# A change to a kernel

A Trainium2 kernel in raw Bass. Each change is traced through the code before it is run; then its result is given, and at the end why.

## The inputs

From the reference program:

~~~python
kernel_name = 'mk_gnn_preln_d2_gnn_r8_c13c04'
~~~

The reference program's inputs, by name, type and shape:

~~~text
x: float32 [6250, 160]
src: int32 [106250]
dst: int32 [106250]
edge_attr_16: float32 [106250, 16]
edge_attr_4: float32 [106250, 4]
edge_attr_8: float32 [106250, 8]
L0_gnn_W1_s: float32 [64, 64]
L0_gnn_W1_v: float32 [32, 32]
L0_gnn_fc_w1: float32 [8, 64]
L0_gnn_fc_b1: float32 [64]
L0_gnn_fc_w2: float32 [64, 192]
L0_gnn_fc_b2: float32 [192]
L0_gnn_W2_s: float32 [96, 96]
L0_gnn_W2_v: float32 [96, 32]
L0_gnn_Wsc_s: float32 [64, 96]
L0_gnn_Wsc_v: float32 [32, 32]
L1_gnn_gamma_s: float32 [64]
L1_gnn_beta_s: float32 [64]
L1_gnn_gamma_v: float32 [32]
L1_gnn_Ws_src: float32 [64, 64]
L1_gnn_Wv_src: float32 [32, 32]
L1_gnn_Ws_dst: float32 [64, 64]
L1_gnn_Wv_dst: float32 [32, 32]
L1_gnn_W_rbf: float32 [16, 224]
L1_gnn_W_alpha: float32 [96, 64]
L1_gnn_alpha_dot: float32 [1, 4, 16]
L1_gnn_Ws_val: float32 [96, 64]
L1_gnn_Wv_val: float32 [128, 32]
L1_gnn_Wg: float32 [64, 32]
L1_gnn_w2_ss: float32 [64]
L1_gnn_w2_sv: float32 [64]
L1_gnn_w2_vs: float32 [32]
L1_gnn_w2_vv0: float32 [32]
L1_gnn_w2_vv1: float32 [32]
L1_gnn_Ws_vlin: float32 [96, 64]
L1_gnn_Wv_vlin: float32 [128, 32]
L1_gnn_Wps: float32 [64, 64]
L1_gnn_Wpv: float32 [32, 32]
~~~

## The kernel

This version passes the check below. Parts that the changes do not touch are left out, as marked.

~~~python
from contextlib import ExitStack
import numpy as np
import concourse.bass as bass
from concourse import mybir
F32 = mybir.dt.float32
I32 = mybir.dt.int32
ALU = mybir.AluOpType
ACT = mybir.ActivationFunctionType
AX = mybir.AxisListType.X
P = 128
N = 6250
E = 106250
S0, V0 = 64, 32
D = S0 + 3 * V0
NB0, HID, WN0 = 8, 64, 2 * S0 + 2 * V0
NB1, WN1 = 16, 2 * S0 + 3 * V0
HEADS, AS, AV = 4, 16, 8
LANES = 4
GE = P * LANES
GROUPS = -(-E // GE)
# ... lines 21 to 27 left out
QW = 352
# ... lines 29 to 33 left out
def sweep(eng, n, step, lag=0, first=None, last=0, unroll=2):
    first = first or unroll
    end = n - last - (n - last) % unroll
    for g in range(first):
        step(g - g % unroll, g % unroll)
    with eng.Fori(first, end - unroll + 1, unroll) as i:
        for par in range(unroll):
            step(i, par)
    for g in range(end, n + lag):
        step(g - g % unroll, g % unroll)
def back(i, par, lag, unroll=2):
    q = (par - lag) % unroll
    return i + (par - lag - q), q
def live(i, par, n):
    return not isinstance(i, int) or 0 <= i + par < n
def landed(i, par, slots, n):
    return i * (16 * n // slots) + (par // slots + 1) * 16 * n
def left(i, par, slots, n):
    return i * (16 * n // slots) + par // slots * 16 * n
def uses(i, n):
    return i * (8 * n) + 16 * n
def wait(eng, sem, val):
    if not isinstance(val, int) or val > 0:
        eng.wait_ge(sem, val)
def bc(ap, shape):
    return ap.to_broadcast(shape)
class Kernel:
    def __init__(self, nc, ctx, a):
        self.nc, self.ctx, self.a = nc, ctx, a
        self.psum = ctx.enter_context(nc.psum_tensor("psum", [P, 8 * 512], F32))
# ... lines 64 to 66 left out
        self.table_src = dram("table_src", [NP, D])
        self.table_dst = dram("table_dst", [NP, D])
# ... lines 69 to 74 left out
        sb = self.sb
        self.ident = sb("ident", [P, P])
# ... lines 77 to 82 left out
    def bank(self, i, n=1):
        return self.psum[:, 512 * i:512 * (i + n)]
    def wait(self, eng, sem, val):
        wait(eng, sem, val)
        if not isinstance(val, int):
            eng.sem_inc(self.s_begin[eng.engine], 1)
    def sb(self, name, shape, dt=F32, ctx=None):
        return (ctx or self.ctx).enter_context(self.nc.sbuf_tensor(name, shape, dt))
    def sem(self, name):
        return self.ctx.enter_context(self.nc.semaphore(name))
class Chain:
    def __init__(self, eng, sem):
        self.eng, self.sem, self.n = eng, sem, 0
# ... lines 96 to 102 left out
        sb = lambda name, shape, dt=F32: k.sb(name, shape, dt, ctx)
# ... lines 104 to 164 left out
    n, done, r = w.shape[0], 0, 0
# ... lines 166 to 173 left out
def node_phase(k, layer):
    nc, a, W = k.nc, k.a, WINDOWS
    L = f"n{layer}_"
    cols = 352 if layer == 0 else 320
    with ExitStack() as ctx:
        sb = lambda name, shape, dt=F32: k.sb(L + name, shape, dt, ctx)
# ... lines 180 to 189 left out
        s_load, s_zero, s_chain = k.sem(L + "load"), k.sem(L + "zero"), k.sem(L + "chain")
# ... lines 191 to 193 left out
        s_store = [k.sem(L + f"store{q}") for q in range(2)]
        turn_ps = [k.bank(0), k.bank(1)]
# ... lines 196 to 198 left out
        with nc.Block() as block:
# ... lines 200 to 233 left out
            def _(pool):
                pool.memset(wt[:, :, :], 0.0).then_inc(s_zero, 1)
                pool.wait_ge(s_ready, 1)
                def copy(i, par):
                    k.wait(pool, s_turn, i + (par - 1))
                    pool.tensor_copy(stage[:, par, :], feat[:, i + par, :] if isinstance(i, int) else
                                     feat[:, bass.ds(i + par, 1), :]).then_inc(s_stage, 1)
                sweep(pool, W, copy)
            @block.tensor
            def _(pe):
                def turn(i, par):
                    pe.wait_ge(s_stage, i + (par + 1))
                    wait(pe, s_turned, (i + (par - 1)) * 2)
                    pe.transpose(turn_ps[par][:, 0:P], stage[:, par, 0:P], k.ident[:, :])
                    pe.transpose(turn_ps[par][0:D - P, P:2 * P], stage[:, par, P:D], k.ident[:, :]).then_inc(s_turn, 1)
# ... lines 249 to 254 left out
                def step(i, par):
                    if live(i, par, W):
                        turn(i, par)
                    j, q = back(i, par, 1)
                    if live(j, q, W):
                        product(j, q)
# ... lines 261 to 263 left out
            def _(act):
# ... lines 265 to 267 left out
                def evacuate(i, par):
                    act.wait_ge(s_turn, i + (par + 1))
                    wait(act, s_prod, i + (par - 1))
                    act.copy(turned[:, par, 0:P], turn_ps[par][:, 0:P]).then_inc(s_turned, 1)
                    act.copy(turned[0:D - P, par, P:2 * P], turn_ps[par][0:D - P, P:2 * P]).then_inc(s_turned, 1)
                sweep(act, W, evacuate)
            @block.vector
            def _(dve):
# ... lines 276 to 287 left out
                def scale_of(x, scratch, lo, hi, inv_n, turn):
                    link(dve.tensor_tensor(scratch[:, :, lo:hi], x[:, :, lo:hi], x[:, :, lo:hi], ALU.mult))
                    link(dve.tensor_reduce(rstd, scratch[:, :, lo:hi], AX, ALU.add))
                    dve.tensor_scalar(stat[:, 2, :], rstd, inv_n, EPS, ALU.mult, ALU.add).then_inc(s_std_in, 1)
                    dve.wait_ge(s_std_out, turn)
                    link(dve.reciprocal(rstd, stat[:, 3, :]))
                if layer == 0:
                    dve.wait_ge(s_load, 16)
# ... lines 296 to 300 left out
                else:
# ... lines 302 to 305 left out
                    dve.wait_ge(s_load, 48)
# ... lines 307 to 327 left out
                def emit(i, par):
                    dve.wait_ge(s_prod, i + (par + 1))
                    wait(dve, s_store[par], i * (8 * n_store))
# ... lines 331 to 337 left out
def layer0_update(k):
    nc, a, W = k.nc, k.a, WINDOWS
    with ExitStack() as ctx:
        sb = lambda name, shape, dt=F32: k.sb("u_" + name, shape, dt, ctx)
# ... lines 342 to 349 left out
        turn_ps = [k.bank(0), k.bank(1)]
# ... lines 351 to 357 left out
        with nc.Block() as block:
# ... lines 359 to 371 left out
            def _(pe):
                def turn(i, par):
                    pe.wait_ge(s_sums[par], uses(i, 1))
                    wait(pe, s_turned, i + (par - 1))
                    for c in range(4):
                        m = min(P, AGG0 - c * P)
                        ins = pe.transpose(turn_ps[par][0:m, c * P:(c + 1) * P], sums[:, par, c * P:c * P + m], k.ident[:, :])
                    ins.then_inc(s_turn, 1)
                def product(i, par):
                    pe.wait_ge(s_turned, i + (par + 1))
                    wait(pe, s_out, i + (par - 1))
                    for c in range(4):
                        m = min(P, AGG0 - c * P)
                        ins = pe.matmul(prod_ps[par][:, 0:192], turned[0:m, par, c * P:(c + 1) * P], wt[0:m, c, :],
                                        start=(c == 0), stop=(c == 3))
                    ins.then_inc(s_prod, 1)
                def step(i, par):
                    if live(i, par, W):
                        turn(i, par)
                    j, q = back(i, par, 1)
                    if live(j, q, W):
                        product(j, q)
# ... lines 394 to 396 left out
            def _(act):
                def evacuate(i, par):
                    act.wait_ge(s_turn, i + (par + 1))
                    wait(act, s_prod, i + (par - 1))
                    act.copy(turned[:, par, 0:384], turn_ps[par][:, 0:384])
                    act.copy(turned[0:AGG0 - 384, par, 384:512], turn_ps[par][0:AGG0 - 384, 384:512]).then_inc(s_turned, 1)
# ... lines 403 to 406 left out
            def _(dve):
# ... lines 408 to 417 left out
                def add(i, par):
                    dve.wait_ge(s_prod, i + (par + 1))
                    j = bass.ds(i + par, 1)
                    dve.tensor_tensor(k.selfc[:, j, :], k.selfc[:, j, :],
                                      prod_ps[par][:, 0:192].rearrange("p (a n) -> p a n", a=1), ALU.add).then_inc(s_out, 1)
# ... lines 423 to 430 left out
def edges0(k):
    nc, a = k.nc, k.a
    U = 4
    with ExitStack() as ctx:
        sb = lambda name, shape, dt=F32: k.sb("e0_" + name, shape, dt, ctx)
        fc1, b1 = sb("fc1", [NB0, HID]), sb("b1", [HID, 1])
        fc2 = sb("fc2", [HID + 1, WN0])
        idx, dst = sb("idx", [P, U, LANES], I32), sb("dst", [P, U, LANES], I32)
# ... lines 439 to 446 left out
        msg = sb("msg", [P, 2, LANES, AGG0])
        acc = sb("acc", [P, 2, AGG0])
        names = ["weights", "ones", "hid", "hidS", "wps", "vec", "agg", "acc", "x0", "far"]
        s_weights, s_ones, s_hid, s_hidS, s_wps, s_vec, s_agg, s_acc, s_x0, s_far = [k.sem("e0_" + n) for n in names]
        s_load = [k.sem(f"e0_load{q}") for q in range(U)]
# ... lines 452 to 454 left out
        w_ps = [k.bank(q, 2).rearrange("p (l n) -> p l n", l=LANES) for q in (1, 3)]
# ... lines 456 to 458 left out
        with nc.Block() as block:
            @block.sync
            def _(sp):
# ... lines 462 to 465 left out
                def load(i, par):
                    g = sp.value_load(k.step_group[0:1, bass.ds(i + par, 1)], min_val=0, max_val=GROUPS - 1)
                    k.wait(sp, s_gather[par], left(i, par, U, 4))
                    k.wait(sp, s_vec, (i + (par - U + 1)) * NV)
                    k.wait(sp, s_far, (i + (par - U + 1)) * NF)
                    k.wait(sp, s_hid, i + (par - U + 1))
                    for t, name in ((idx, "src_g"), (dst, "dst_g"), (sh, "ea6_g")):
                        out = t[:, par, :, :].rearrange("p l c -> p (l c)") if name == "ea6_g" else t[:, par, :]
                        sp.dma_start(out, a[name][bass.ds(g * P, P), :]).then_inc(s_load[par], 16)
                    sp.dma_start(embed[:, par, :], a["ea8_g"][bass.ds(g * NB0, NB0), :]).then_inc(s_load[par], 16)
# ... lines 476 to 479 left out
                def step(i, par):
                    if live(i, par, STEPS):
                        load(i, par)
                    j, q = back(i, par, 5, U)
                    if live(j, q, STEPS):
                        flush(j, q)
# ... lines 486 to 489 left out
            def _(pool):
                pool.memset(hid[HID:HID + 1, :, :], 1.0).then_inc(s_ones, 1)
                def gather(i, par):
                    k.wait(pool, s_load[par], landed(i, par, U, 4))
                    k.wait(pool, s_vec, (i + (par - U + 1)) * NV)
# ... lines 495 to 502 left out
            def _(pe):
                def hidden(i, par):
                    pe.wait_ge(s_load[par], landed(i, par, U, 4))
                    wait(pe, s_hidS, i + par)
                    pe.matmul(hid_ps[0:HID, :], fc1[:, :], embed[:, par, :], start=True, stop=True).then_inc(s_hid, 1)
                def weights(i, par):
                    pe.wait_ge(s_hidS, i + (par + 1))
                    wait(pe, s_vec, (i + (par - 1)) * NV)
                    for lane in range(LANES):
                        ins = pe.matmul(w_ps[par % 2][:, lane, 0:WN0], hid[:, par % 2, lane * P:(lane + 1) * P], fc2[:, :],
                                        start=True, stop=True)
                    ins.then_inc(s_wps, 1)
                def sums(i, par):
                    pe.wait_ge(s_vec, (i + (par + 1)) * NV)
                    pe.wait_ge(s_far, (i + (par + 1)) * NF)
                    wait(pe, s_acc, i + (par - 1))
                    for lane in range(LANES):
                        ins = pe.matmul(agg_ps[par % 2][:, 0:AGG0], sel[:, par % 2, lane, :], msg[:, par % 2, lane, :],
                                        start=(lane == 0), stop=(lane == LANES - 1))
                    ins.then_inc(s_agg, 1)
                def step(i, par):
                    if live(i, par, STEPS):
                        hidden(i, par)
                    j, q = back(i, par, 1, U)
                    if live(j, q, STEPS):
                        weights(j, q)
                    j, q = back(i, par, 3, U)
                    if live(j, q, STEPS):
                        sums(j, q)
# ... lines 532 to 535 left out
            def _(act):
# ... lines 537 to 541 left out
                def times_y0(i, par):
                    act.wait_ge(s_load[par], landed(i, par, U, 4))
                    act.wait_ge(s_gather[par], landed(i, par, U, 4))
                    wait(act, s_vec, (i + (par - 1)) * NV)
                    for lane in range(LANES):
                        act.mul(x0[:, par % 2, lane, :], xg[:, par, lane, :], sh[:, par, lane, 0:1]).then_inc(s_x0, 1)
                def far_lanes(i, par):
                    act.wait_ge(s_vec, (i + par) * NV + 2)
# ... lines 550 to 554 left out
                def step(i, par):
                    j, q = back(i, par, 2, U)
                    if live(j, q, STEPS):
                        times_y0(j, q)
                    j, q = back(i, par, 3, U)
                    if live(j, q, STEPS):
                        far_lanes(j, q)
                    if live(i, par, STEPS):
                        silu(i, par)
                sweep(act, STEPS, step, 3, unroll=U)
            @block.vector
            def _(dve):
                def messages(i, par):
                    done = Count(dve, s_vec, i + par, NV)
                    t = par % 2
                    dve.wait_ge(s_load[par], landed(i, par, U, 4))
                    dve.wait_ge(s_gather[par], landed(i, par, U, 4))
# ... lines 572 to 595 left out
                def step(i, par):
                    if live(i, par, STEPS):
                        messages(i, par)
                    j, q = back(i, par, 2, U)
                    if live(j, q, STEPS):
                        add_sums(j, q)
                sweep(dve, STEPS, step, 2, unroll=U)
def accumulate(k, dve, s_agg, s_acc, s_flush, acc, agg_ps, width):
    def add_sums(i, par):
        t = par % 2
        dve.wait_ge(s_agg, i + (par + 1))
        wait(dve, s_flush[t], left(i, par, 2, 1))
# ... lines 608 to 610 left out
        else:
            dve.scalar_tensor_tensor(acc[:, t, :], acc[:, 1 - t, :], k.step_keep[:, bass.ds(i + par, 1)],
                                     agg_ps[t][:, 0:width], ALU.mult, ALU.add).then_inc(s_acc, 1)
    return add_sums
class Count:
    def __init__(self, eng, sem, item, per):
        self.eng, self.sem, self.item, self.per, self.n = eng, sem, item, per, 0
    def __call__(self, ins):
        self.n += 1
        assert self.n <= self.per
        ins.then_inc(self.sem, 1)
    def at(self, n):
        self.eng.wait_ge(self.sem, self.item * self.per + n)
    def last(self):
# ... lines 625 to 631 stand in the diff
        ws_val, ws_val_t, wg = sb("ws_val", [96, S0]), sb("ws_val_t", [S0, 96]), sb("wg", [S0, V0])
        adot = sb("adot", [P, HEADS * AS])
        w1a, w1b, w1c = sb("w1a", [96, 164]), sb("w1b", [P, P]), sb("w1c", [P, P])
        w2a, w2b, w2c = sb("w2a", [96, D]), sb("w2b", [P, 192]), sb("w2c", [P, 192])
        c2a, c2b, c2c = sb("c2a", [96, 1]), sb("c2b", [P, 1]), sb("c2c", [P, 1])
# ... lines 637 to 643 stand in the diff
        cross_a, cross_b = [sb(f"cross_a{q}", [P, LANES, 96]) for q in range(2)], [sb(f"cross_b{q}", [P, LANES, 96]) for q in range(2)]
        dot2, dot = [sb(f"dot2{q}", [P, LANES, V0]) for q in range(2)], sb("dot", [P, LANES, V0])
        q1, q2 = sb("q1", [P, 2, LANES, QW]), sb("q2", [P, 2, LANES, QW])
        t1, t2 = sb("t1", [P, 3, GE]), sb("t2", [P, 3, GE])
        gate = sb("gate", [P, 2, LANES, V0])
        absa, lin = sb("absa", [P, 2, LANES, HEADS * AS]), sb("lin", [P, 2, LANES, HEADS])
        w_lin = sb("w_lin", [96, HEADS * AS])
        headsum = sb("headsum", [P, LANES, HEADS])
# ... lines 652 to 672 stand in the diff
        Wsv, Wvv, Wvs, Wvl = a["L1_gnn_Ws_val"], a["L1_gnn_Wv_val"], a["L1_gnn_Ws_vlin"], a["L1_gnn_Wv_vlin"]
        col = lambda name: a["L1_gnn_" + name].rearrange("(n a) -> n a", a=1)
        def head_cols(ap, lo, n):
            return ap[:, 0:D].rearrange("p (h n) -> p h n", h=HEADS)[:, :, lo:lo + n]
        def weight_loads():
            by_head = lambda w, n: w.rearrange("p (h n) -> p h n", h=HEADS)
            yield w_rbf[:, :], a["L1_gnn_W_rbf"]
            yield ws_val[:, :], Wsv
# ... lines 681 to 687 stand in the diff
            yield w1c[0:32, 64:96], Wvv[S0:96, :]
            for c in range(3):
                yield w1c[32 + 32 * c:64 + 32 * c, 32 * c:32 * c + 32], Wvv[96:P, :]
            yield head_cols(w2a[:, :], 0, AS), by_head(Wvs, AS)
            yield w2b[0:S0, D:192], Wvl[0:S0, :]
            for c in range(2):
                yield head_cols(w2b[64 + 32 * c:96 + 32 * c, :], AS + AV * c, AV), by_head(Wvl[S0:96, :], AV)
            yield head_cols(w2c[0:32, :], AS + 2 * AV, AV), by_head(Wvl[S0:96, :], AV)
# ... lines 696 to 706 left out
        with nc.Block() as block:
            @block.sync
            def _(sp):
                sp.wait_ge(s_zero, 5)
                n = 0
                for t, w in weight_loads():
                    sp.dma_start(t, w).then_inc(s_weights, 16)
                    n += 16
# ... lines 715 to 721 stand in the diff
                    k.wait(sp, s_sy0, (g - U + 1) * LANES)
                    sp.dma_start(idx_s[:, par, :], a["src_g"][bass.ds(g * P, P), :]).then_inc(s_load[par], 16)
                    sp.dma_start(idx_d[:, par, :], a["dst_g"][bass.ds(g * P, P), :]).then_inc(s_load[par], 16)
                    sp.dma_start(y[:, par, :, :].rearrange("p l c -> p (l c)"),
                                 a["ea6_g"][bass.ds(g * P, P), :]).then_inc(s_load[par], 16)
# ... lines 727 to 737 stand in the diff
                    j, q = back(i, par, 4, U)
# ... lines 739 to 767 stand in the diff
                    j, q = back(i, par, 1, U)
                    if live(j, q, GROUPS):
                        destinations(j, q)
                sweep(pool, GROUPS, step, 1, unroll=U)
# ... lines 772 to 778 stand in the diff
                def radial(i, par):
                    pe.wait_ge(s_load[par], landed(i, par, U, 4))
                    wait(pe, s_tp1, (i + par) * K1)
                    for lane in range(LANES):
# ... lines 783 to 820 stand in the diff
                    wait(pe, s_copied, g)
                    for lane in range(LANES):
                        e = slice(lane * P, (lane + 1) * P)
                        pe.matmul(out_ps[:, lane, 0:192], t2[:, 1, e], w2b[:, :], start=True, stop=False)
                        pe.matmul(out_ps[:, lane, 0:D], t2[0:96, 0, e], w2a[:, :], start=False, stop=False,
                                  skip_group_check=True)
# ... lines 827 to 856 stand in the diff
                    wait(act, s_turn2, (g - 1) * 3)
# ... lines 858 to 865 stand in the diff
                def vectors_y0(i, par):
                    g, t = i + par, par % 2
                    act.wait_ge(s_mid, g * KM + GATED)
# ... lines 869 to 907 stand in the diff
                    r = slice(32 + 32 * c, 64 + 32 * c)
                    link(dve.tensor_scalar(w1c[r, :], w1c[r, :], 1.0 / R2, None, ALU.mult))
                    link(dve.tensor_scalar(c2c[r, :], c2c[r, :], 1.0 / R2, None, ALU.mult))
# ... lines 911 to 917 left out
                three = lambda ap: bc(one(ap), [P, LANES, 3, V0])
                ys = lambda t, lo, n: bc(t[:, :, lo:lo + n].rearrange("p l (c a) -> p l c a", a=1), [P, LANES, n, V0])
                def products(done, v, y, h):
                    a, b = cross_a[h], cross_b[h]
                    done(dve.tensor_tensor(two(a[:, :, 0:64]), two(v[:, :, 32:96]), ys(y, 3, 2), ALU.mult))
                    done(dve.tensor_tensor(one(a[:, :, 64:96]), one(v[:, :, 0:32]), ys(y, 5, 1), ALU.mult))
                    done(dve.tensor_tensor(one(b[:, :, 0:32]), one(v[:, :, 64:96]), ys(y, 2, 1), ALU.mult))
                    done(dve.tensor_tensor(two(b[:, :, 32:96]), two(v[:, :, 0:64]), ys(y, 3, 2), ALU.mult))
                    done(dve.tensor_tensor(vy[h][:, :, :, :], comp(v), ys(y, 1, 3), ALU.mult))
# ... lines 927 to 935 stand in the diff
                    done(dve.tensor_tensor(cross_a[0][:, :, :], cross_a[0][:, :, :], cross_b[0][:, :, :], ALU.subtract))
                    wait(dve, s_turn1, (g - 1) * 3)
                    dve.wait_ge(s_w, g + 1)
                    done.at(5)
                    done(dve.tensor_tensor(dot2[0][:, :, :], vy[0][:, :, 0, :], vy[0][:, :, 1, :], ALU.add))
# ... lines 941 to 944 left out
                    dve.wait_ge(s_msg0, (g + 1) * LANES)
                    done(dve.tensor_tensor(q[:, :, 0:S0], w[:, :, 0:S0], msg0[:, t, :, 0:S0], ALU.mult))
                    done.at(9)
                    done(dve.tensor_tensor(q[:, :, S0:96], w[:, :, 160:192], dot[:, :, :], ALU.mult))
                    done(dve.tensor_tensor(comp(q[:, :, 160:256]), three(w[:, :, 128:160]), comp(msg0[:, t, :, S0:D]), ALU.mult))
                    assert done.n == K1, done.n
                def middle(i, par):
                    g, t = i + par, par % 2
# ... lines 953 to 958 stand in the diff
                    done(dve.tensor_tensor(weighed[:, :, :], absa[:, t],
                                           bc(adot[:, :].rearrange("p (a n) -> p a n", a=1), [P, LANES, HEADS * AS]), ALU.mult))
                    done(dve.tensor_copy(y_late[:, t], yy[:, :, 1:4]))
                    done.at(1)
                    done(dve.tensor_tensor(comp(v), sxy[:, :, :, :], comp(vec_ps[:, :, 0:96]), ALU.add))
                    assert done.n == READ
                    done.at(2)
                    done(dve.tensor_reduce(headsum[:, :, :], weighed[:, :, :].rearrange("p l (h s) -> p l h s", h=HEADS),
                                           AX, ALU.add))
# ... lines 968 to 976 stand in the diff
                    done(dve.tensor_tensor(q[:, :, 256:352], cross_a[1][:, :, :], cross_b[1][:, :, :], ALU.subtract))
                    done.at(12)
                    done(dve.tensor_tensor(dot2[1][:, :, :], vy[1][:, :, 0, :], vy[1][:, :, 1, :], ALU.add))
                    done.at(14)
                    done(dve.tensor_tensor(q[:, :, S0:96], dot2[1][:, :, :], vy[1][:, :, 2, :], ALU.add))
                    assert done.n == KM, done.n
                def post(i, par):
                    g, t = i + par, par % 2
                    done = Count(dve, s_post, g, KP)
# ... lines 986 to 1006 stand in the diff
    with ExitStack() as ctx:
        sb = lambda name, shape, dt=F32: k.sb("sm_" + name, shape, dt, ctx)
        lg, run, top = sb("lg", [P, CH, HEADS]), sb("run", [P, CH, HEADS]), sb("top", [P, CH, HEADS])
# ... lines 1010 to 1016 left out
        s_load, s_chain, s_pe, s_ends = k.sem("sm_load"), k.sem("sm_chain"), k.sem("sm_pe"), k.sem("sm_ends")
# ... lines 1018 to 1020 left out
        with nc.Block() as block:
            @block.sync
            def _(sp):
                sp.dma_start(lg[:, :, :].rearrange("p n h -> p (n h)"), flat(k.logits)).then_inc(s_load, 16)
                for t, off in ((cur[:, :], 1), (near[:, 0, :], 0), (near[:, 1, :], 2)):
                    sp.dma_start(t, edge[off:off + EP].rearrange("(p n) -> p n", p=P)).then_inc(s_load, 16)
# ... lines 1027 to 1030 left out
            def _(pe):
                for d in range(2):
                    pe.wait_ge(s_ends, 2 * d + 1)
                    pe.transpose(k.bank(0)[0:HEADS, 0:P], ends[:, 0:HEADS], k.ident[:, :])
                    pe.transpose(k.bank(0)[0:HEADS, P:2 * P], ends[:, HEADS:2 * HEADS], k.ident[:, :]).then_inc(s_pe, 1)
                    pe.wait_ge(s_ends, 2 * d + 2)
                    pe.transpose(k.bank(1)[:, 0:HEADS], hand[:, :], k.ident[0:HEADS, 0:HEADS]).then_inc(s_pe, 1)
# ... lines 1038 to 1042 left out
            def _(dve):
                link = Chain(dve, s_chain)
                dve.wait_ge(s_load, 64)
# ... lines 1046 to 1072 left out
def sums1(k):
    nc, a = k.nc, k.a
    with ExitStack() as ctx:
        sb = lambda name, shape, dt=F32: k.sb("s1_" + name, shape, dt, ctx)
        dst = sb("dst", [P, 2, LANES], I32)
# ... lines 1078 to 1083 left out
        s_vec, s_agg, s_acc = k.sem("s1_vec"), k.sem("s1_agg"), k.sem("s1_acc")
        s_load = [k.sem(f"s1_load{q}") for q in range(2)]
# ... lines 1086 to 1088 left out
        with nc.Block() as block:
            @block.sync
            def _(sp):
                def load(i, par):
                    g = sp.value_load(k.step_group[0:1, bass.ds(i + par, 1)], min_val=0, max_val=GROUPS - 1)
                    k.wait(sp, s_vec, (i + (par - 1)) * NV)
                    sp.dma_start(dst[:, par, :], a["dst_g"][bass.ds(g * P, P), :]).then_inc(s_load[par], 16)
                    sp.dma_start(ex[:, par, :, :].rearrange("p l h -> p (l h)"),
                                 k.weights_e.rearrange("(q l) h -> q (l h)", l=LANES)[bass.ds(g * P, P), :]).then_inc(s_load[par], 16)
                    sp.dma_start(value[:, par, :, :].rearrange("p l d -> p (l d)"),
                                 k.values.rearrange("(q l) d -> q (l d)", l=LANES)[bass.ds(g * P, P), :]).then_inc(s_load[par], 16)
# ... lines 1100 to 1103 left out
                def step(i, par):
                    if live(i, par, STEPS):
                        load(i, par)
                    j, q = back(i, par, 2)
                    if live(j, q, STEPS):
                        flush(j, q)
# ... lines 1110 to 1113 left out
            def _(pe):
                def sums(i, par):
                    pe.wait_ge(s_vec, (i + (par + 1)) * NV)
                    wait(pe, s_acc, i + (par - 1))
                    for lane in range(LANES):
                        ins = pe.matmul(agg_ps[par][:, 0:AGG1], sel[:, par, lane, :], rhs[:, par, lane, :],
                                        start=(lane == 0), stop=(lane == LANES - 1))
                    ins.then_inc(s_agg, 1)
                sweep(pe, STEPS, sums)
            @block.vector
            def _(dve):
                def weigh(i, par):
                    done = Count(dve, s_vec, i + par, NV)
                    dve.wait_ge(s_load[par], uses(i, 3))
# ... lines 1128 to 1137 left out
                def step(i, par):
                    if live(i, par, STEPS):
                        weigh(i, par)
                    j, q = back(i, par, 1)
                    if live(j, q, STEPS):
                        add_sums(j, q)
                sweep(dve, STEPS, step, 1)
def output(k):
    nc, a, W = k.nc, k.a, WINDOWS
    with ExitStack() as ctx:
        sb = lambda name, shape, dt=F32: k.sb("o_" + name, shape, dt, ctx)
# ... lines 1149 to 1155 left out
        s_stage, s_turn, s_turned, s_prod, s_out = [k.sem("o_" + n) for n in ("stage", "turn", "turned", "prod", "out")]
        s_store = [k.sem(f"o_store{q}") for q in range(2)]
        turn_ps, prod_ps = [k.bank(0), k.bank(1)], [k.bank(2), k.bank(3)]
        n_dma = 17 * 16
        with nc.Block() as block:
# ... lines 1161 to 1164 left out
            def _(sp):
# ... lines 1166 to 1174 left out
                def store(i, par):
# ... lines 1176 to 1178 left out
                    sp.dma_start(a["out"][bass.ds(g * P, m), :], outb[0:m, par, :]).then_inc(s_store[par], 16)
                sweep(sp, W, store)
                sp.wait_ge(s_store[0], 16 * ((W + 1) // 2))
                sp.wait_ge(s_store[1], 16 * (W // 2))
            @block.tensor
            def _(pe):
                def turn(i, par):
                    pe.wait_ge(s_stage, i + (par + 1))
                    wait(pe, s_turned, (i + (par - 1)) * 2)
                    pe.transpose(turn_ps[par][:, 0:P], stage[:, par, 0:P], k.ident[:, :])
                    pe.transpose(turn_ps[par][0:D - P, P:2 * P], stage[:, par, P:D], k.ident[:, :]).then_inc(s_turn, 1)
# ... lines 1190 to 1195 left out
                def step(i, par):
                    if live(i, par, W):
                        turn(i, par)
                    j, q = back(i, par, 1)
                    if live(j, q, W):
                        product(j, q)
# ... lines 1202 to 1204 left out
            def _(act):
                def evacuate(i, par):
                    act.wait_ge(s_turn, i + (par + 1))
                    wait(act, s_prod, i + (par - 1))
                    act.copy(turned[:, par, 0:P], turn_ps[par][:, 0:P]).then_inc(s_turned, 1)
                    act.copy(turned[0:D - P, par, P:2 * P], turn_ps[par][0:D - P, P:2 * P]).then_inc(s_turned, 1)
                sweep(act, W, evacuate)
            @block.vector
            def _(dve):
# ... lines 1214 to 1224 left out
                def emit(i, par):
                    dve.wait_ge(s_prod, i + (par + 1))
                    wait(dve, s_store[par], i * 8)
# ... lines 1228 to 1230 left out
                    dve.tensor_tensor(outb[:, par, S0:D].rearrange("p (a m c) -> p a c m", a=1, c=3),
                                      prod_ps[par][:, S0:D].rearrange("p (a c m) -> p a c m", a=1, c=3),
                                      k.resid[:, j, S0:D].rearrange("p a (c m) -> p a c m", c=3), ALU.add).then_inc(s_out, 1)
                def step(i, par):
                    if live(i, par, W):
                        scale(i, par)
                    j, q = back(i, par, 1)
                    if live(j, q, W):
                        emit(j, q)
# ... lines 1240 to 1254 left out
def kernel(**inputs):
# ... lines 1256 to 1262 left out
    src = _np.pad(lay(inputs["src"]), (0, pad))
    dst = _np.pad(lay(inputs["dst"]), (0, pad), constant_values=N)
# ... lines 1265 to 1284 left out
~~~

## The check

Each version is built for the chip and then run in the instruction-level simulator with its race detector on. The run must end, and the outputs must be finite and agree with the reference within bounds. A version can fail by a data race, a semaphore race, a deadlock, NaN or inf, wrong values, a read of memory that it has not written, or a refusal by the build. The simulator fills memory that was never written with NaN and refuses most reads of bytes that still belong to an earlier tile.

## Change 1, to the kernel above

~~~diff
--- before.py
+++ after.py
@@ -625,7 +625,7 @@
         self.at(self.n)
 def edges1(k):
     nc, a = k.nc, k.a
-    U = 4
+    U, SLOTS = 8, 4
     with ExitStack() as ctx:
         sb = lambda name, shape, dt=F32: k.sb("e1_" + name, shape, dt, ctx)
         w_rbf = sb("w_rbf", [NB1, WN1])
@@ -637,7 +637,7 @@
         idx_s, idx_d = sb("idx_s", [P, U, LANES], I32), sb("idx_d", [P, U, LANES], I32)
         y = sb("y", [P, U, LANES, 6])
         rbf = sb("rbf", [NB1, U, GE])
-        msg = sb("msg", [P, U, LANES, D])
+        msg = sb("msg", [P, SLOTS, LANES, D])
         msg0 = sb("msg0", [P, 2, LANES, D])
         y_late = sb("y_late", [P, 2, LANES, 3])
         vy = [sb(f"vy{q}", [P, LANES, 3, V0]) for q in range(2)]
@@ -652,21 +652,22 @@
         weighed = sb("weighed", [P, LANES, HEADS * AS])
         val = sb("val", [P, 2, LANES, 96])
         sxy, sxy_late = sb("sxy", [P, LANES, 3, V0]), sb("sxy_late", [P, LANES, 3, V0])
-        outv = sb("outv", [P, U, LANES, 192])
-        outl = sb("outl", [P, U, LANES, HEADS])
+        outv = sb("outv", [P, SLOTS, LANES, 192])
+        outl = sb("outl", [P, SLOTS, LANES, HEADS])
         names = ["zero", "weights", "chain", "pre", "wg", "ready", "w", "tp1", "mid", "post", "turn1", "turned1", "turn2",
-                 "turned2", "val", "sig", "sy0", "prod2", "copied", "msg0", "vy0"]
+                 "turned2", "val", "sig", "sy0", "prod2", "copied", "msg0", "vy0", "vec"]
         (s_zero, s_weights, s_chain, s_pre, s_wg, s_ready, s_w, s_tp1, s_mid, s_post, s_turn1, s_turned1, s_turn2,
-         s_turned2, s_val, s_sig, s_sy0, s_prod2, s_copied, s_msg0, s_vy0) = [k.sem("e1_" + n) for n in names]
+         s_turned2, s_val, s_sig, s_sy0, s_prod2, s_copied, s_msg0, s_vy0, s_vec) = [k.sem("e1_" + n) for n in names]
         s_load = [k.sem(f"e1_load{q}") for q in range(U)]
-        s_src = [k.sem(f"e1_src{q}") for q in range(U)]
-        s_dst = [k.sem(f"e1_dst{q}") for q in range(U)]
-        s_store = [k.sem(f"e1_store{q}") for q in range(U)]
+        s_src = [k.sem(f"e1_src{q}") for q in range(SLOTS)]
+        s_dst = [k.sem(f"e1_dst{q}") for q in range(SLOTS)]
+        s_store = [k.sem(f"e1_store{q}") for q in range(SLOTS)]
         w_ps = k.bank(0, 2).rearrange("p (l n) -> p l n", l=LANES)
-        turn_ps = k.bank(2)
-        val_ps = k.bank(3, 2).rearrange("p (l n) -> p l n", l=LANES)
+        turn_ps = [k.bank(2), k.bank(3)]
+        val_ps = k.bank(4).rearrange("p (l n) -> p l n", l=LANES)
         vec_ps = k.bank(5).rearrange("p (l n) -> p l n", l=LANES)
         out_ps = k.bank(6, 2).rearrange("p (l n) -> p l n", l=LANES)
+        ALPHA = 192
         K1, KM, KP = 13, 15, 4
         READ, GATED = 4, 6
         CHUNKS = ((0, 96), (96, P), (224, P))
@@ -681,7 +682,7 @@
             yield wg[:, :], a["L1_gnn_Wg"]
             yield adot[:, :], a["L1_gnn_alpha_dot"].rearrange("a h s -> a (h s)").to_broadcast([P, HEADS * AS])
             yield w1a[:, 0:S0], Wsv
-            yield w1a[:, 96:160], a["L1_gnn_W_alpha"]
+            yield w1a[:, 100:164], a["L1_gnn_W_alpha"]
             yield w1b[0:S0, 96:P], Wvv[0:S0, :]
             yield w1b[64:96, 0:32], Wvv[S0:96, :]
             yield w1b[96:P, 32:64], Wvv[S0:96, :]
@@ -715,7 +716,7 @@
                 assert n == n_weights, n
                 def load(i, par):
                     g = i + par
-                    k.wait(sp, s_dst[par], left(i, par, U, 4))
+                    k.wait(sp, s_dst[par % SLOTS], left(i, par - SLOTS, SLOTS, 4))
                     k.wait(sp, s_w, g - U + 1)
                     k.wait(sp, s_mid, (g - U + 1) * KM)
                     k.wait(sp, s_vy0, (g - U + 1) * LANES)
@@ -727,11 +728,12 @@
                     sp.dma_start(rbf[:, par, :], a["ea16_g"][bass.ds(g * NB1, NB1), :]).then_inc(s_load[par], 16)
                 def store(i, par):
                     g = i + par
+                    slot = par % SLOTS
                     k.wait(sp, s_post, (g + 1) * KP)
                     sp.dma_start(k.values.rearrange("(q l) d -> q l d", l=LANES)[bass.ds(g * P, P), :, :],
-                                 outv[:, par, :, 0:D]).then_inc(s_store[par], 16)
+                                 outv[:, slot, :, 0:D]).then_inc(s_store[slot], 16)
                     sp.dma_start(k.logits.rearrange("(q l) h -> q (l h)", l=LANES)[bass.ds(g * P, P), :],
-                                 outl[:, par, :, :].rearrange("p l h -> p (l h)")).then_inc(s_store[par], 16)
+                                 outl[:, slot, :, :].rearrange("p l h -> p (l h)")).then_inc(s_store[slot], 16)
                 def step(i, par):
                     if live(i, par, GROUPS):
                         load(i, par)
@@ -739,29 +741,31 @@
                     if live(j, q, GROUPS):
                         store(j, q)
                 sweep(sp, GROUPS, step, 4, unroll=U)
-                for q in range(U):
-                    sp.wait_ge(s_store[q], 32 * (GROUPS // U))
+                for q in range(SLOTS):
+                    sp.wait_ge(s_store[q], 32 * (GROUPS // SLOTS))
             @block.gpsimd
             def _(pool):
                 for t in (w1b, w1c, w2a, w2b, w2c):
                     pool.memset(t[:, :], 0.0).then_inc(s_zero, 1)
                 def sources(i, par):
                     k.wait(pool, s_load[par], landed(i, par, U, 4))
-                    k.wait(pool, s_tp1, (i + (par - U + 1)) * K1)
-                    k.wait(pool, s_msg0, (i + (par - U + 1)) * LANES)
+                    slot = par % SLOTS
+                    k.wait(pool, s_tp1, (i + (par - SLOTS + 1)) * K1)
+                    k.wait(pool, s_msg0, (i + (par - SLOTS + 1)) * LANES)
                     for lane in range(LANES):
                         pool.indirect_dma_start(
-                            out=msg[:, par, lane, :], out_offset=None, in_=k.table_src[:, :],
+                            out=msg[:, slot, lane, :], out_offset=None, in_=k.table_src[:, :],
                             in_offset=bass.IndirectOffsetOnAxis(ap=idx_s[:, par, lane:lane + 1], axis=0),
-                        ).then_inc(s_src[par], 16)
+                        ).then_inc(s_src[slot], 16)
                 def destinations(i, par):
-                    k.wait(pool, s_src[par], landed(i, par, U, 4))
+                    slot = par % SLOTS
+                    k.wait(pool, s_src[slot], landed(i, par, SLOTS, 4))
                     for lane in range(LANES):
                         pool.indirect_dma_start(
-                            out=msg[:, par, lane, :], out_offset=None, in_=k.table_dst[:, :],
+                            out=msg[:, slot, lane, :], out_offset=None, in_=k.table_dst[:, :],
                             in_offset=bass.IndirectOffsetOnAxis(ap=idx_d[:, par, lane:lane + 1], axis=0),
                             compute_op=ALU.add,
-                        ).then_inc(s_dst[par], 16)
+                        ).then_inc(s_dst[slot], 16)
                 def step(i, par):
                     if live(i, par, GROUPS):
                         sources(i, par)
@@ -772,7 +776,7 @@
             @block.tensor
             def _(pe):
                 pe.wait_ge(s_weights, n_weights)
-                pe.transpose(turn_ps[0:S0, 0:96], ws_val[:, :], k.ident[0:96, 0:96]).then_inc(s_pre, 1)
+                pe.transpose(turn_ps[0][0:S0, 0:96], ws_val[:, :], k.ident[0:96, 0:96]).then_inc(s_pre, 1)
                 pe.wait_ge(s_wg, 1)
                 pe.matmul(val_ps[0:96, 0, 0:V0], ws_val_t[:, :], wg[:, :], start=True, stop=True).then_inc(s_pre, 1)
                 pe.wait_ge(s_ready, 1)
@@ -783,38 +787,53 @@
                         ins = pe.matmul(w_ps[:, lane, 0:WN1], rbf[:, par, lane * P:(lane + 1) * P], w_rbf[:, :],
                                         start=True, stop=True)
                     ins.then_inc(s_w, 1)
-                def turn(src, chunk, sem):
+                def turn(src, chunk, bank, sem):
                     lo, m = CHUNKS[chunk]
                     for lane in range(LANES):
-                        ins = pe.transpose(turn_ps[0:m, lane * P:(lane + 1) * P], src[:, lane, lo:lo + m], k.ident[:, :])
+                        ins = pe.transpose(turn_ps[bank][0:m, lane * P:(lane + 1) * P], src[:, lane, lo:lo + m],
+                                           k.ident[:, :])
                     ins.then_inc(sem, 1)
-                def turn_first(i, par):
+                def turn_first(i, par, chunk):
                     g = i + par
                     pe.wait_ge(s_tp1, (g + 1) * K1)
-                    wait(pe, s_turned2, (g - 1) * 3)
-                    for c in range(3):
-                        wait(pe, s_turned1, g * 3 + c)
-                        turn(q1[:, par % 2], c, s_turn1)
-                def turn_second(i, par):
+                    if chunk < 2:
+                        wait(pe, s_turned2, (g - 2) * 3 + chunk + 2)
+                    else:
+                        pe.wait_ge(s_turned1, g * 3 + 1)
+                    turn(q1[:, par % 2], chunk, chunk % 2, s_turn1)
+                def turn_second(i, par, chunk):
                     g = i + par
                     pe.wait_ge(s_mid, (g + 1) * KM)
                     pe.wait_ge(s_vy0, (g + 1) * LANES)
                     pe.wait_ge(s_sy0, (g + 1) * LANES)
-                    pe.wait_ge(s_turned1, min(g + 2, GROUPS) * 3 if isinstance(g, int) else (g + 2) * 3)
-                    for c in range(3):
-                        wait(pe, s_turned2, g * 3 + c)
-                        turn(q2[:, par % 2], c, s_turn2)
+                    if chunk < 2:
+                        last = isinstance(g, int) and g == GROUPS - 1
+                        pe.wait_ge(s_turned1, GROUPS * 3 if last else (g + 1) * 3 + chunk + 2)
+                        if last:
+                            pe.wait_ge(s_turned2, (GROUPS - 1) * 3)
+                    else:
+                        pe.wait_ge(s_turned2, g * 3 + 1)
+                    turn(q2[:, par % 2], chunk, (chunk + 1) % 2, s_turn2)
                 def values(i, par):
+                    g = i + par
+                    pe.wait_ge(s_turned1, g * 3 + 1)
+                    wait(pe, s_sig, g * 4)
+                    wait(pe, s_copied, g - 1)
+                    for lane in range(LANES):
+                        e = slice(lane * P, (lane + 1) * P)
+                        pe.matmul(val_ps[:, lane, 0:100], t1[0:96, 0, e], w1a[:, 0:100], start=True, stop=True)
+                        ins = pe.matmul(out_ps[:, lane, ALPHA:ALPHA + 64], t1[0:96, 0, e], w1a[:, 100:164],
+                                        start=True, stop=True)
+                    ins.then_inc(s_val, 1)
+                def vectors(i, par):
                     g = i + par
                     pe.wait_ge(s_turned1, (g + 1) * 3)
                     wait(pe, s_mid, (g - 1) * KM + READ)
-                    wait(pe, s_sig, g * 4)
                     for lane in range(LANES):
                         e = slice(lane * P, (lane + 1) * P)
-                        pe.matmul(val_ps[:, lane, 0:164], t1[0:96, 0, e], w1a[:, :], start=True, stop=True)
                         pe.matmul(vec_ps[:, lane, :], t1[:, 1, e], w1b[:, :], start=True, stop=False)
                         ins = pe.matmul(vec_ps[:, lane, :], t1[:, 2, e], w1c[:, :], start=False, stop=True)
-                    ins.then_inc(s_val, 1)
+                    ins.then_inc(s_vec, 1)
                 def outputs(i, par):
                     g = i + par
                     pe.wait_ge(s_turned2, (g + 1) * 3)
@@ -827,30 +846,36 @@
                         ins = pe.matmul(out_ps[:, lane, 0:192], t2[:, 2, e], w2c[:, :], start=False, stop=True)
                     ins.then_inc(s_prod2, 1)
                 def step(i, par):
-                    if live(i, par, GROUPS):
-                        turn_first(i, par)
-                    j, q = back(i, par, -1, U)
-                    if not isinstance(j, int) or j + q < GROUPS:
-                        radial(j, q)
-                    if live(i, par, GROUPS):
+                    this, (j, q), (n, r) = live(i, par, GROUPS), back(i, par, 1, U), back(i, par, -1, U)
+                    if this:
+                        turn_first(i, par, 0)
+                        turn_first(i, par, 1)
+                    if not isinstance(n, int) or n + r < GROUPS:
+                        radial(n, r)
+                    if this:
+                        turn_first(i, par, 2)
                         values(i, par)
-                    j, q = back(i, par, 1, U)
                     if live(j, q, GROUPS):
-                        turn_second(j, q)
+                        turn_second(j, q, 0)
+                        turn_second(j, q, 1)
+                    if this:
+                        vectors(i, par)
+                    if live(j, q, GROUPS):
+                        turn_second(j, q, 2)
                         outputs(j, q)
                 radial(0, 0)
                 sweep(pe, GROUPS, step, 1, last=U, unroll=U)
             @block.scalar
             def _(act):
                 act.wait_ge(s_pre, 1)
-                act.copy(ws_val_t[:, :], turn_ps[0:S0, 0:96]).then_inc(s_wg, 1)
-                def evacuate(i, par, dst, turn_sem, turned_sem):
+                act.copy(ws_val_t[:, :], turn_ps[0][0:S0, 0:96]).then_inc(s_wg, 1)
+                def evacuate(i, par, dst, bank, turn_sem, turned_sem):
                     g = i + par
                     for c, (lo, m) in enumerate(CHUNKS):
                         act.wait_ge(turn_sem, g * 3 + (c + 1))
                         if c == 0:
-                            wait(act, s_val if dst is t1 else s_prod2, g)
-                        act.copy(dst[0:m, c, :], turn_ps[0:m, :]).then_inc(turned_sem, 1)
+                            wait(act, s_vec if dst is t1 else s_prod2, g)
+                        act.copy(dst[0:m, c, :], turn_ps[(bank + c) % 2][0:m, :]).then_inc(turned_sem, 1)
                 def gates(i, par):
                     g, t = i + par, par % 2
                     act.wait_ge(s_val, g + 1)
@@ -858,8 +883,8 @@
                     wait(act, s_mid, (g - 1) * KM)
                     act.activation(q2[:, t, :, 96:160], val_ps[:, :, 0:S0], ACT.Sigmoid).then_inc(s_sig, 1)
                     act.activation(gate[:, t], val_ps[:, :, S0:96], ACT.Sigmoid).then_inc(s_sig, 1)
-                    act.activation(absa[:, t], val_ps[:, :, 96:160], ACT.Abs).then_inc(s_sig, 1)
-                    act.copy(lin[:, t], val_ps[:, :, 160:164]).then_inc(s_sig, 1)
+                    act.activation(absa[:, t], out_ps[:, :, ALPHA:ALPHA + 64], ACT.Abs).then_inc(s_sig, 1)
+                    act.copy(lin[:, t], val_ps[:, :, 96:100]).then_inc(s_sig, 1)
                     act.wait_ge(s_sig, (g + 1) * 4)
                     for lane in range(LANES):
                         act.mul(q2[:, t, lane, 0:S0], q2[:, t, lane, 96:160], y[:, par, lane, 0:1]).then_inc(s_sy0, 1)
@@ -869,39 +894,41 @@
                     for lane in range(LANES):
                         act.mul(q2[:, t, lane, 160:256], val[:, t, lane, :], y[:, par, lane, 0:1]).then_inc(s_vy0, 1)
                 def messages_y0(i, par):
-                    act.wait_ge(s_dst[par], landed(i, par, U, 4))
+                    act.wait_ge(s_load[par], landed(i, par, U, 4))
+                    act.wait_ge(s_dst[par % SLOTS], landed(i, par, SLOTS, 4))
                     wait(act, s_tp1, (i + (par - 1)) * K1)
                     for lane in range(LANES):
-                        act.mul(msg0[:, par % 2, lane, :], msg[:, par, lane, :], y[:, par, lane, 0:1]).then_inc(s_msg0, 1)
+                        act.mul(msg0[:, par % 2, lane, :], msg[:, par % SLOTS, lane, :], y[:, par, lane, 0:1]).then_inc(s_msg0, 1)
                 def copy_out(i, par):
                     act.wait_ge(s_prod2, i + (par + 1))
-                    wait(act, s_store[par], left(i, par, U, 2))
-                    act.copy(outv[:, par, :, :], out_ps[:, :, 0:192]).then_inc(s_copied, 1)
-                def step(i, par):
-                    if live(i, par, GROUPS):
-                        evacuate(i, par, t1, s_turn1, s_turned1)
-                    j, q = back(i, par, 1, U)
+                    wait(act, s_store[par % SLOTS], left(i, par, SLOTS, 2))
+                    act.copy(outv[:, par % SLOTS, :, :], out_ps[:, :, 0:192]).then_inc(s_copied, 1)
+                def step(i, par):
+                    this, (j, q), (o, r) = live(i, par, GROUPS), back(i, par, 1, U), back(i, par, 2, U)
+                    if live(o, r, GROUPS):
+                        copy_out(o, r)
+                    if this:
+                        evacuate(i, par, t1, 0, s_turn1, s_turned1)
                     if live(j, q, GROUPS):
                         vectors_y0(j, q)
-                    if live(i, par, GROUPS):
+                    if this:
                         gates(i, par)
-                    p, r = back(i, par, -1, U)
-                    if not isinstance(p, int) or p + r < GROUPS:
-                        messages_y0(p, r)
                     if live(j, q, GROUPS):
-                        evacuate(j, q, t2, s_turn2, s_turned2)
-                        copy_out(j, q)
+                        evacuate(j, q, t2, 1, s_turn2, s_turned2)
+                    n, r = back(i, par, -1, U)
+                    if not isinstance(n, int) or n + r < GROUPS:
+                        messages_y0(n, r)
                 messages_y0(0, 0)
-                sweep(act, GROUPS, step, 1, last=U, unroll=U)
+                sweep(act, GROUPS, step, 2, last=U, unroll=U)
             @block.vector
             def _(dve):
                 link = Chain(dve, s_chain)
                 dve.wait_ge(s_weights, n_weights)
                 dve.wait_ge(s_pre, 2)
                 link(dve.tensor_copy(w1a[:, S0:96], val_ps[0:96, 0, 0:V0]))
-                link(dve.tensor_tensor(w_lin[:, :], w1a[:, 96:160], adot[0:96, :], ALU.mult))
+                link(dve.tensor_tensor(w_lin[:, :], w1a[:, 100:164], adot[0:96, :], ALU.mult))
                 link(dve.tensor_scalar(w_lin[:, :], w_lin[:, :], 0.6, None, ALU.mult))
-                link(dve.tensor_reduce(w1a[:, 160:164], w_lin[:, :].rearrange("p (h s) -> p h s", h=HEADS), AX, ALU.add))
+                link(dve.tensor_reduce(w1a[:, 96:100], w_lin[:, :].rearrange("p (h s) -> p h s", h=HEADS), AX, ALU.add))
                 link(dve.tensor_scalar(adot[:, :], adot[:, :], 0.4, None, ALU.mult))
                 link(dve.tensor_scalar(w1a[S0:96, :], w1a[S0:96, :], 1.0 / R3, None, ALU.mult))
                 for c in range(3):
@@ -927,9 +954,9 @@
                 def first(i, par):
                     g, t = i + par, par % 2
                     done = Count(dve, s_tp1, g, K1)
-                    m, yy, q, w = msg[:, par], y[:, par], q1[:, t], w_ps
+                    m, yy, q, w = msg[:, par % SLOTS], y[:, par], q1[:, t], w_ps
                     dve.wait_ge(s_load[par], landed(i, par, U, 4))
-                    dve.wait_ge(s_dst[par], landed(i, par, U, 4))
+                    dve.wait_ge(s_dst[par % SLOTS], landed(i, par, SLOTS, 4))
                     wait(dve, s_tp1, g * K1)
                     products(done, m[:, :, S0:D], yy, 0)
                     done.at(4)
@@ -953,6 +980,7 @@
                     done = Count(dve, s_mid, g, KM)
                     yy, q, v = y[:, par], q2[:, t], val[:, t]
                     dve.wait_ge(s_sig, (g + 1) * 4)
+                    dve.wait_ge(s_vec, g + 1)
                     wait(dve, s_mid, g * KM)
                     wait(dve, s_vy0, (g - 1) * LANES)
                     done(dve.tensor_tensor(sxy[:, :, :, :], three(vec_ps[:, :, 96:P]), ys(yy, 1, 3), ALU.mult))
@@ -968,9 +996,9 @@
                     done.at(4)
                     done(dve.tensor_tensor(comp(v), comp(v), three(gate[:, t]), ALU.mult))
                     assert done.n == GATED
-                    wait(dve, s_store[par], left(i, par, U, 2))
+                    wait(dve, s_store[par % SLOTS], left(i, par, SLOTS, 2))
                     done.at(5)
-                    done(dve.tensor_tensor(outl[:, par, :, :], headsum[:, :, :], lin[:, t], ALU.add))
+                    done(dve.tensor_tensor(outl[:, par % SLOTS, :, :], headsum[:, :, :], lin[:, t], ALU.add))
                     done.at(6)
                     products(done, v, yy, 1)
                     done.at(11)
@@ -986,21 +1014,21 @@
                     dve.wait_ge(s_copied, g + 1)
                     wait(dve, s_post, g * KP)
                     dve.wait_ge(s_mid, (g + 1) * KM)
-                    done(dve.tensor_tensor(sxy_late[:, :, :, :], three(outv[:, par, :, D:192]), ys(y_late[:, t], 0, 3), ALU.mult))
+                    done(dve.tensor_tensor(sxy_late[:, :, :, :], three(outv[:, par % SLOTS, :, D:192]), ys(y_late[:, t], 0, 3), ALU.mult))
                     done.at(1)
                     for c in range(3):
                         lo = AS + AV * c
-                        o = outv[:, par, :, 0:D].rearrange("p l (h n) -> p l h n", h=HEADS)[:, :, :, lo:lo + AV]
+                        o = outv[:, par % SLOTS, :, 0:D].rearrange("p l (h n) -> p l h n", h=HEADS)[:, :, :, lo:lo + AV]
                         done(dve.tensor_tensor(o, o, sxy_late[:, :, c, :].rearrange("p l (h n) -> p l h n", h=HEADS), ALU.add))
                 def step(i, par):
                     if live(i, par, GROUPS):
                         first(i, par)
+                    j, q = back(i, par, 1, U)
+                    if live(j, q, GROUPS):
+                        middle(j, q)
                     j, q = back(i, par, 2, U)
                     if live(j, q, GROUPS):
                         post(j, q)
-                    j, q = back(i, par, 1, U)
-                    if live(j, q, GROUPS):
-                        middle(j, q)
                 sweep(dve, GROUPS, step, 2, unroll=U)
 def softmax_weights(k):
     nc, a = k.nc, k.a
~~~

### Trace

1. Hunks in order. U becomes 8 and SLOTS = 4 appears; idx_s, idx_d, y, rbf and s_load follow U, while msg, outv, outl, s_src, s_dst and s_store follow SLOTS. s_vec is new. turn_ps splits into banks 2 and 3, val_ps shrinks to bank 4, and out_ps (banks 6, 7) gains ALPHA columns 192:256. W_alpha moves to w1a[:, 100:164] and the lin columns to 96:100. SP, gpsimd, ACT and DVE get slot indices; PE turns interleave by chunk; values splits into values and vectors; ACT's copy_out lags 2; DVE runs middle before post.

2. Counts. GROUPS = ceil(106250/512) = 208, divisible by 8 and 4. PE sweep: 0..7 printed, Fori from 8 to 192, then 200..208. ACT ends at 209, where o = 207. `back(i, par, -1, U)` at par 7 gives q = 0, i + 8. Final store wait: 32*52 = 1664 equals 52 uses of two DMAs.

3. Slot arithmetic. `landed(i, par, SLOTS, 4)` = i*16 + (par//4+1)*64. Group 4: 128; group 8: 192; group 12: 256, all right for second, third and fourth use. `left(i, par - SLOTS, SLOTS, 4)` for load 8: 128 - 64 = 64, group 0's destinations; load 12: 128, group 4's. Loads 0 to 7 give at most 0 and are skipped. Store waits: group 4 gives 32, group 8 gives 64.

4. Can two groups feed one s_dst or s_src at once? The Trainium skill's DMA page warns that two DMAs in flight on one semaphore can satisfy a wait early. sources(4) waits `(i + (par - SLOTS + 1)) * K1`, so first(0) finished, and first(0) had waited for s_dst 64, which needed s_src 64. Group 4 increments only after 64 is complete. The store semaphore is similar: store(4) needs post(4), after copy_out(4), which waited for 32. No mixing.

5. Is idx, y or rbf overwritten early? Load 8 waits for s_dst of group 0, s_w 1, s_mid KM, s_vy0 and s_sy0 of group 0. idx_d, rbf and y readers are covered; messages_y0(0) precedes first(0) through s_msg0. post reads y_late rather than y. ACT's added s_load wait covers y directly.

6. Turn banks. PE order in step g: first0 (bank 0), first1 (1), radial, first2 (0), values, second0 of g-1 (1), second1 (0), vectors, second2 (1), outputs. first0 waits turned2 ≥ (g-2)*3+2, the evacuation of second1(g-2), last user of bank 0. first1 waits for second2(g-2). first2 waits turned1 g*3+1. second0(j) waits (j+1)*3+2, first1(j+1). second1 waits (j+1)*3+3, first2(j+1). second2 waits turned2 j*3+1. ACT uses banks (0,1,0) and (1,0,1), matching.

7. Edge: in step 1, first0's value is -1 and first1's is 0, so neither waits, yet bank 0 was last written by first2(0). Is that evacuated? PE already passed vectors(0), whose `pe.wait_ge(s_turned1, (g + 1) * 3)` demands 3. Covered. At g = 207, second waits for 624 and turned2 ≥ 621, so second2(206) has been copied.

8. out_ps sharing. The PSUM page says a start clears bits over the whole 2 KiB bank on the quadrants written, and that TensorE and ScalarE on one bank collide. values(g) is issued wholly before outputs(g-1), and each outputs lane closes before the next lane starts, so no open sum is cleared. Single-matmul values groups need no earlier bits.

9. Collision: values(g) against copy_out. values waits s_copied g-1, so copy_out(g-2), the last reader, is done; outputs(g-1) has not been issued. outputs(g-1) against gates(g) reading ALPHA: outputs waits turned2 ≥ g*3. ACT issues evacuate(g-1, t2) after gates(g), and gates itself holds at `act.wait_ge(s_sig, (g + 1) * 4)`. So the Abs read has completed. values(g) overwriting ALPHA waits s_sig g*4.

10. t1 and vec_ps. evacuate into t1 waits s_vec ≥ g; vectors(g-1) is later than values(g-1) on PE, whose matmuls complete in program order per the skill's TensorE page. vectors waits s_mid (g-1)*KM+READ for vec_ps, and middle waits s_vec g+1. val_ps is read only by gates, under s_val and s_sig.

11. Weights. DVE writes w1a 64:96 from val_ps, then 96:100 from w_lin, which reads 100:164. DMA fills 0:64 and 100:164. All 164 columns have a writer; matmuls take 0:100 and 100:164; gates reads lin from val_ps 96:100. 100 fits the 128-wide lane; ALPHA+64 = 256 fits out_ps's lane.

12. Deadlock, middle step g. DVE first(g) needs radial(g) (PE step g-1) and messages_y0(g) (end of ACT step g-1). The latter follows evacuate(g-2, t2), needing second(g-2) in PE step g-1; that needs middle(g-2), in DVE step g-1, vectors_y0(g-2), earlier on ACT, and evacuate(g-1). vectors(g-1) precedes second2(g-2) and needs middle(g-2)'s READ only. values(g-1) needs copy_out(g-3), first on ACT step g-1, needing outputs(g-3) of PE step g-2. middle(g-1) needs vectors(g-1) and gates(g-1), both of step g-1. No edge points forward.

13. SP and gpsimd. store(g-4) waits for post(g-4), in DVE step g-2; that needs loads up to about g-1, already issued. destinations(g) follows sources(g+1), which needs first(g-3) and load(g+1). copy_out(g) needs store(g-4), issued after load(g), which needs only group g-8. Free of cycles. In the tail, step 209's copy_out(207) feeds post(207).

14. DVE swap: middle(g-1) writes another y_late slot than post(g-2) reads; middle(g) rewrites post(g-2)'s half a step later, with first(g+1) and its waits between.

15. Space: rbf grows 8192 bytes, y 384, idx 128 per partition. The visible edges1 buffers come to about 105 KB; the persistent ones are partly left out, so no total forms. Five semaphores are added; that total is not visible either.

16. Weighing: no fault was found. The riskiest new access is ALPHA inside out_ps, read by ACT while PE holds the same banks; `pe.wait_ge(s_turned2, (g + 1) * 3)` behind gates closes it. What remains is unseen space. The forecast is a pass.

Verdict before the run: it passes the check (chance of passing: 87 in 100).

### Result

The version passed the check.

## Why change 1 passed

A near version failed with a data race:

~~~text
PsumBankConflict: PSUM bank conflict (core 0): Activation READ(psum) and the earlier PE WRITE(psum) both use PSUM bank 6, partitions 0-31, and nothing orders them: the earlier instruction is PE instruction #3202 and engine Activation is only synchronized with PE instructions through #3198.
Prior Instruction I-3626 :  PE Matmult out=[dt.float32@psum_set+3520:[[4096, 128], [1, 64]]] in=[dt.float32@e1_w1a_set+100:[[164, 96], [1, 64]], dt.float32@e1_t1_set+128:[[1536, 96], [1, 128]]] start_tensor_calc=True stop_tensor_calc=True tile_size=(128, 128) tile_position=(0, 0) 
[cut]
~~~

From that version to this one:

~~~diff
--- before.py
+++ after.py
@@ -819,4 +819,5 @@
                     pe.wait_ge(s_turned1, g * 3 + 1)
                     wait(pe, s_sig, g * 4)
+                    wait(pe, s_copied, g - 1)
                     for lane in range(LANES):
                         e = slice(lane * P, (lane + 1) * P)
@@ -905,8 +906,8 @@
                 def step(i, par):
                     this, (j, q), (o, r) = live(i, par, GROUPS), back(i, par, 1, U), back(i, par, 2, U)
+                    if live(o, r, GROUPS):
+                        copy_out(o, r)
                     if this:
                         evacuate(i, par, t1, 0, s_turn1, s_turned1)
-                    if live(o, r, GROUPS):
-                        copy_out(o, r)
                     if live(j, q, GROUPS):
                         vectors_y0(j, q)
~~~

The easiest place to break is `out_ps`, banks 6 and 7, which now serves two purposes: `outputs` writes columns 0:192, and `values` writes `ALPHA:ALPHA + 64` of the same lanes. ScalarE's `copy_out` reads the first range while TensorE may be starting the second. The columns are disjoint, but the Trainium skill's PSUM page puts the collision at bank and quadrant, whatever the address.

`values(g)` follows `outputs(g-2)` on TensorE, and `copy_out(g-2)` reads that result. `wait(pe, s_copied, g - 1)` holds the new matmuls until g-1 copies have completed, that is, through group g-2. `copy_out(g-2)` must then come before `gates(g)` in ScalarE's step g, because `gates(g)` needs `s_val` from `values(g)`. It is issued first, ahead of `evacuate(g, t1)`, which the wait itself does not require: the three copies of `evacuate(g, t1)` need only turns and the matmuls of `vectors(g-1)`, all of which TensorE issues before `values(g)`.

The near version lacked that wait and issued `copy_out` after `evacuate`. Its message names a PE Matmult reading `e1_w1a_set+100`, 64 columns wide, which is the alpha matmul in `values`, and an Activation read of bank 6 synchronized only through PE instruction #3198, not #3202. The reading instruction is cut, but in `edges1` only `copy_out` and `gates` read `out_ps` on ScalarE, and `gates` waits on `s_val` for these matmuls, which leaves `copy_out`.

The opposite direction holds too: `outputs(g-1)` waits for `s_turned2` of g*3, which ScalarE raises only after `gates(g)` has waited for its own `s_sig` increments.

On a chip. No chip run of this version is shown, and a pass in the simulator leaves that open.

The trace in hindsight. The forecast was right. Step 9 decided it: `values` "waits s_copied g-1, so copy_out(g-2), the last reader, is done", and the Abs read ends before `outputs(g-1)`. The near version's failure bears this out. One clause is too broad: step 10 says that `val_ps` is read only by `gates`, but VectorE also reads it once before the sweep, in `link(dve.tensor_copy(w1a[:, S0:96], val_ps[0:96, 0, 0:V0]))`, as step 11 itself notes. The conclusions of the other steps hold. Step 15 left the space total open because persistent buffers are left out; the pass settles that the build accepts the space and the five added semaphores. Step 12 gave the place of `copy_out` at the head of ScalarE's step, without saying that the new wait only requires it to stand ahead of `gates`.

To carry over. When a second matmul result moves into spare columns of a PSUM bank, check every reader of the old columns against the new writes by bank and quadrant, and check that the reader is issued early enough for the new wait to be met.
